# A change to a kernel

A Trainium2 kernel in Tile. Each change is traced through the code before it is run; then its result is given, and at the end why.

## The inputs

The reference program's inputs, by name, type and shape:

~~~text
L0_attn_a_x: float32 [4, 1024, 256]
L0_attn_a_W_dq: float32 [128, 256]
L0_attn_a_W_uq: float32 [256, 128]
L0_attn_a_W_dkv: float32 [128, 256]
L0_attn_a_W_uk: float32 [256, 128]
L0_attn_a_W_uv: float32 [256, 128]
L0_attn_a_W_o: float32 [256, 256]
L0_attn_b_conv_w: float32 [256, 4]
L0_attn_b_Wq: float32 [256, 128]
L0_attn_b_Wk: float32 [256, 128]
L0_attn_b_Wv: float32 [256, 256]
L0_attn_b_Wb: float32 [256, 4]
L0_attn_b_Wg: float32 [256, 256]
L0_attn_b_norm_w: float32 [64]
L0_attn_b_Wo: float32 [256, 256]
L0_ffn_wf: float32 [256, 256]
L0_ffn_uf: float32 [256, 256]
L0_ffn_bf: float32 [256]
L0_ffn_wi: float32 [256, 256]
L0_ffn_ui: float32 [256, 256]
L0_ffn_bi: float32 [256]
L0_ffn_wc: float32 [256, 256]
L0_ffn_uc: float32 [256, 256]
L0_ffn_bc: float32 [256]
L0_ffn_wo: float32 [256, 256]
L0_ffn_uo: float32 [256, 256]
L0_ffn_bo: float32 [256]
L0_ffn_in_c: float32 [256]
~~~

## The kernel

This version passes the check below. Parts that the changes do not touch are left out, as marked.

~~~python
import math
from contextlib import ExitStack
import concourse.bass as bass
import concourse.tile as tile
from concourse import mybir
from concourse.bass import ds
from concourse.masks import make_identity
from concourse._compat import with_exitstack
F32 = mybir.dt.float32
BF16 = mybir.dt.bfloat16
AF = mybir.ActivationFunctionType
ALU = mybir.AluOpType
AX = mybir.AxisListType
PSUM = bass.MemoryType.PSUM
P = 128
B, T, C = 4, 1024, 256
KC = C // P
NBP = B // 2
CH = 64
NCH = T // CH
EPS = 1e-5
NEG = -1e30
NH, HS = 16, 16
QL = KVL = 128
H, DK, DV = 4, 32, 64
# ... lines 26 to 45 stand in the diff
                nc.vector.tensor_scalar(
                    xn, x[:, g0 + i, :], mv[:, i, 0:1], rs[:, i : i + 1], ALU.subtract, ALU.mult
                )
                for kc in range(KC):
                    o = ps[:, kc, ci, :]
                    if off is not None:
                        o = ps[:, kc].rearrange("p b (c t) -> p b c t", c=2)[:, :, ci, :]
                    nc.tensor.transpose(o, xn[:, ds(kc * P, P)], k.ident)
            if off is None:
                nc.scalar.copy(dst[:, :, c : c + 2, :], ps)
            else:
                nc.scalar.copy(dst[:, :, :, ds(off + c * CH, 2 * CH)], ps)
# ... lines 58 to 69 stand in the diff
                eng = nc.sync if q == 0 else nc.scalar
                eng.dma_start(
                    out=xa[:, b, ds(4 * q, 4), :],
                    in_=x[b, ds(q * 512, 512), :].rearrange("(n p) d -> p n d", p=P),
                )
        wdqT = wp.tile([P, KC, QL], F32, name="wdqT")
# ... lines 76 to 86 stand in the diff
            wuk = pp.tile([P, KC, KVL], F32, name="wuk")
            wuv = pp.tile([P, KC, KVL], F32, name="wuv")
            woT = pp.tile([P, KC, C], F32, name="woT")
# ... lines 90 to 248 stand in the diff
        big = es.enter_context(tc.tile_pool(name="f_big", bufs=2))
        sm = es.enter_context(tc.tile_pool(name="f_sm", bufs=3))
        pps = es.enter_context(tc.tile_pool(name="f_ps", bufs=8, space=PSUM))
        xnT = []
        for bp in range(NBP):
            t = big.tile([P, KC, NCH, P], F32, tag="xnT", name="xnT")
            layer_norm_T(k, sm, pps, k.X[:, bp], 0, NCH, t)
            xnT.append(t)
        cur = big.tile([P, KC, T], F32, tag="c", name="c")
        for m in range(KC):
            nc.vector.tensor_copy(cur[:, m, :], f["in_c"][:, m : m + 1].broadcast_to([P, T]))
        cdup = big.tile([P, KC, NCH, 2, CH], F32, tag="cdup", name="cdup", bufs=1)
        for t in range(B):
            x = xnT[t // 2].rearrange("p k c (b t) -> p k c b t", b=2)[:, :, :, t % 2, :]
            last = t == B - 1
            new = None if last else big.tile([P, KC, T], F32, tag="c", name="c")
            for n in range(T // 512):
                cols, chunks = ds(n * 512, 512), ds(n * 8, 8)
                for m in range(KC):
                    act = []
                    for gate, fn in (("f", AF.Sigmoid), ("i", AF.Sigmoid), ("c", AF.Tanh)):
                        ps = pps.tile([P, 512], F32, tag="ps1", name="ps_gate")
                        for kc in range(KC):
                            nc.tensor.matmul(
                                ps, f["w" + gate][:, kc, ds(m * P, P)], x[:, kc, chunks, :],
                                start=kc == 0, stop=False,
                            )
                        for kc in range(KC):
                            nc.tensor.matmul(
                                ps, f["u" + gate][:, kc, ds(m * P, P)], cur[:, kc, cols],
                                start=False, stop=kc == KC - 1,
                            )
                        a = sm.tile([P, 512], F32, tag="g" + gate, name="gate")
                        nc.scalar.activation(a, ps, fn, bias=f["b" + gate][:, m : m + 1])
                        act.append(a)
                    nc.gpsimd.tensor_tensor(act[1], act[1], act[2], ALU.mult)
                    nc.vector.tensor_tensor(act[0], act[0], cur[:, m, cols], ALU.mult)
                    if last:
                        cd = cdup[:, m, chunks]
                        nc.vector.tensor_tensor(
                            cd[:, :, 0, :], act[0].rearrange("p (c t) -> p c t", t=CH),
                            act[1].rearrange("p (c t) -> p c t", t=CH), ALU.add,
                        )
                        nc.gpsimd.tensor_copy(cd[:, :, 1, :], cd[:, :, 0, :])
                    else:
                        nc.vector.tensor_tensor(new[:, m, cols], act[0], act[1], ALU.add)
            cur = new
        for c in range(NCH):
            ps = pps.tile([P, C], F32, tag="ps1", name="ps_e")
            for kc in range(KC):
                nc.tensor.matmul(ps, cdup[:, kc, c], f["uo"][:, kc, :], start=kc == 0, stop=kc == KC - 1)
            e = sm.tile([P, C], F32, tag="e", name="e")
            nc.vector.tensor_tensor(e, ps, f["bo"], ALU.add)
            for bp in range(NBP):
                ps = pps.tile([P, C], F32, tag="ps1", name="ps_h")
                for kc in range(KC):
                    nc.tensor.matmul(
                        ps, xnT[bp][:, kc, c], f["wo"][:, kc, :], start=kc == 0, stop=kc == KC - 1
                    )
                h = sm.tile([P, C], F32, tag="h", name="h")
                nc.vector.tensor_tensor(h, ps, e, ALU.add)
                nc.scalar.activation(h, h, AF.Tanh)
                xs = k.X[:, bp, c, :]
                nc.gpsimd.tensor_tensor(xs, xs, h, ALU.add)
            if out is not None and c % 4 == 3:
                store(k, out, c // 4)
def store(k, out, q):
    for bp in range(NBP):
        for b2 in range(2):
            k.nc.sync.dma_start(
                out=out[2 * bp + b2, ds(q * 4 * CH, 4 * CH), :].rearrange("(c t) d -> t c d", t=CH),
                in_=k.X[ds(b2 * CH, CH), bp, ds(4 * q, 4), :],
            )
def delta_net(k, w):
    nc, tc = k.nc, k.tc
    with ExitStack() as es:
        wp = es.enter_context(tc.tile_pool(name="d_w", bufs=1))
        big = es.enter_context(tc.tile_pool(name="d_big", bufs=1))
        sm = es.enter_context(tc.tile_pool(name="d_sm", bufs=2))
        kp = es.enter_context(tc.tile_pool(name="d_keep", bufs=3))
        pps = es.enter_context(tc.tile_pool(name="d_ps", bufs=6, space=PSUM))
        pst = es.enter_context(tc.tile_pool(name="d_state", bufs=1, space=PSUM))
        wa = wp.tile([P, KC, 512], F32, name="wa")
        wb = wp.tile([P, KC, C + H], F32, name="wb")
        wo = wp.tile([P, KC, C], F32, name="wo")
        cw = wp.tile([P, KC, 4], F32, name="cw")
        normw = wp.tile([P, DV], F32, name="normw")
        for dst, n in (
            (wa[:, :, 0:P], "Wq"), (wa[:, :, P : 2 * P], "Wk"), (wa[:, :, 2 * P :], "Wv"),
            (wb[:, :, 0:C], "Wg"), (wb[:, :, C:], "Wb"), (wo, "Wo"), (cw, "conv_w"),
        ):
            nc.sync.dma_start(out=dst, in_=w[n].rearrange("(k p) m -> p k m", p=P))
        nc.sync.dma_start(out=normw, in_=w["norm_w"].partition_broadcast(P))
        def select(ap, pattern, mul, base, op=ALU.is_ge, fill=0.0):
            nc.gpsimd.affine_select(
                out=ap, in_=ap, pattern=pattern, compare_op=op, fill=fill, base=base,
                channel_multiplier=mul,
            )
        m3 = wp.tile([P, 3, P], F32, name="m3")
# ... lines 348 to 351 left out
        nc.gpsimd.memset(m3[CH:P, 0, 0:CH], 0.0)
        nc.gpsimd.memset(m3[0:CH, 1:3, CH:P], 0.0)
        m2 = wp.tile([P, 2, P], F32, name="m2")
        nc.gpsimd.memset(m2, 0.0)
        select(m2[:, 0, :], [[-1, P]], 1, -1, ALU.not_equal, -1.0)
        select(m2[:, 1, :], [[1, P]], -1, -1, ALU.not_equal, -1.0)
# ... lines 358 to 361 left out
        for n in LEVELS:
            t = wp.tile([P, 2, CH], F32, name=f"ml{n}")
            nc.gpsimd.memset(t, 1.0)
            nb = CH // n
# ... lines 366 to 370 left out
        mbd = wp.tile([P, C], F32, name="mbd")
        nc.gpsimd.memset(mbd, 0.0)
        for h in range(H):
            nc.gpsimd.memset(mbd[ds(DK * h, DK), ds(DV * h, DV)], 1.0)
        zero = wp.tile([P, 512], F32, name="zero")
        nc.gpsimd.memset(zero, 0.0)
        ex = [wp.tile([P, 3, H, P], F32, name=f"ex{i}") for i in range(2)]
        for t in ex:
            nc.gpsimd.memset(t, 0.0)
        kx = [wp.tile([P, 2, P], F32, name=f"kx{i}") for i in range(4)]
# ... lines 381 to 383 left out
        for bp in range(NBP):
            t = pst.tile([P, 2, C], F32, name=f"st{bp}")
            nc.tensor.matmul(
                t.rearrange("p b d -> p (b d)"), zero[:, 0:P], zero, start=True, stop=True,
                skip_group_check=True,
            )
            st.append(t)
            sbd.append(wp.tile([P, 2, C], F32, name=f"sbd{bp}"))
        hist, hT = [], []
        for bp in range(NBP):
            t = wp.tile([P, KC, 2, 3], F32, name=f"hist{bp}")
            nc.gpsimd.memset(t, 0.0)
            hist.append(t)
            hT.append(big.tile([P, KC, NCH, 2, CH], F32, name=f"hT{bp}"))
        BL = 256
        def conv(bp, blk):
            xp = sm.tile([P, KC, 2, 3 + BL], F32, tag="xp", name="xp")
            nc.gpsimd.tensor_copy(xp[:, :, :, 0:3], hist[bp])
            layer_norm_T(k, sm, pps, k.X[:, bp], blk * BL // CH, (blk + 1) * BL // CH, xp, 3 - blk * BL)
            nc.gpsimd.tensor_copy(hist[bp], xp[:, :, :, BL:])
            for kc in range(KC):
                h = sm.tile([P, 2, BL], F32, tag="ch", name="ch")
                for i in range(4):
                    xs = xp[:, kc, :, ds(i, BL)]
                    if i == 0:
                        nc.vector.tensor_scalar(h, xs, cw[:, kc, 0:1], None, ALU.mult)
                    else:
                        nc.vector.scalar_tensor_tensor(
                            h, xs, cw[:, kc, i : i + 1], h, ALU.mult, ALU.add
                        )
                sg = sm.tile([P, 2, BL], F32, tag="csg", name="csg")
                nc.scalar.activation(sg, h, AF.Sigmoid)
                nc.gpsimd.tensor_tensor(
                    hT[bp][:, kc, ds(blk * BL // CH, BL // CH)].rearrange("p c b t -> p b c t"),
                    h.rearrange("p b (c t) -> p b c t", t=CH),
                    sg.rearrange("p b (c t) -> p b c t", t=CH), ALU.mult,
                )
        n_tile = 0
        def prepare(bp, c, r):
# ... lines 423 to 426 left out
            pa = pps.tile([P, 512], F32, tag="ps1", name="ps_qkv")
            for kc in range(KC):
                nc.tensor.matmul(pa, hT[bp][:, kc, c], wa[:, kc, :], start=kc == 0, stop=kc == KC - 1)
            pg = pps.tile([P, C + H], F32, tag="ps1", name="ps_gb")
            for kc in range(KC):
                nc.tensor.matmul(pg, hT[bp][:, kc, c], wb[:, kc, :], start=kc == 0, stop=kc == KC - 1)
            yield
            sg = sm.tile([P, C + H], F32, tag="sg", name="sg")
            nc.scalar.activation(sg, pg, AF.Sigmoid)
            beta = sg[:, C:]
            r.gs = kp.tile([P, H, DV], F32, tag="gs", name="gs")
            nc.vector.tensor_tensor(r.gs.rearrange("p h d -> p (h d)"), pg[:, 0:C], sg[:, 0:C], ALU.mult)
            nc.gpsimd.tensor_tensor(
                r.gs, r.gs, normw.unsqueeze(1).broadcast_to([P, H, DV]), ALU.mult
            )
            sq = sm.tile([P, 2 * H, DK], F32, tag="sq", name="sq")
            nc.scalar.activation(sq.rearrange("p h d -> p (h d)"), pa[:, 0 : 2 * P], AF.Square)
            rn = sm.tile([P, 2 * H], F32, tag="rn", name="rn")
            nc.vector.tensor_reduce(rn, sq, AX.X, ALU.add)
            nc.gpsimd.tensor_scalar(rn, rn, 1e-24, None, ALU.max)
            nc.gpsimd.tensor_tensor(rn, rn, k.mhalf, ALU.pow)
            qk = sm.tile([P, 3 * H, DK], F32, tag="qk", name="qk")
            nc.vector.tensor_tensor(
                qk[:, 0 : 2 * H, :], pa[:, 0 : 2 * P].rearrange("p (h d) -> p h d", d=DK),
                rn.unsqueeze(2).broadcast_to([P, 2 * H, DK]), ALU.mult,
            )
            kn = qk[:, H : 2 * H, :]
            nc.gpsimd.tensor_tensor(
                qk[:, 2 * H :, :], kn, beta.unsqueeze(2).broadcast_to([P, H, DK]), ALU.mult
            )
            for b2 in range(2):
                rows = ds(b2 * CH, CH)
                nc.gpsimd.tensor_copy(
                    kxt[rows, b2, :].rearrange("p (h d) -> p h d", d=DK), qk[rows, H : 2 * H, :]
                )
            r.vb = kp.tile([P, H, DV], F32, tag="vb", name="vb")
            nc.vector.tensor_tensor(
                r.vb, pa[:, 2 * P :].rearrange("p (h d) -> p h d", d=DV),
                beta.unsqueeze(2).broadcast_to([P, H, DV]), ALU.mult,
            )
            yield
            pt = pps.tile([P, 3, P], F32, tag="ps1", name="ps_qkT")
            for i in range(3):
                nc.tensor.transpose(pt[:, i, :], qk[:, ds(i * H, H), :], k.ident)
            r.qkT = kp.tile([P, 3, P], F32, tag="qkT", name="qkT")
            nc.scalar.copy(r.qkT, pt)
            for h in range(H):
                rows = ds(DK * h, DK)
                if h % 2:
                    nc.scalar.copy(e[rows, :, h, :], pt[rows, :, :])
                else:
                    nc.vector.tensor_copy(e[rows, :, h, :], pt[rows, :, :])
            yield
            aat = sm.tile([P, 2, H, P], F32, tag="aat", name="aat")
            r.pm = kp.tile([P, H, P], F32, tag="pm", name="pm")
            for i, (l, x, dst) in enumerate(((2, 1, aat[:, 0]), (1, 2, aat[:, 1]), (1, 0, r.pm))):
                ps = pps.tile([P, H, P], F32, tag="ps1", name="ps_a")
# ... lines 484 to 487 left out
                nc.vector.tensor_tensor(
                    dst, ps, m3[:, i, :].unsqueeze(1).broadcast_to([P, H, P]), ALU.mult
# ... lines 490 to 492 left out
            for s in range(2):
                nc.gpsimd.tensor_tensor(
                    t[:, s], aat[:, s], m2[:, s, :].unsqueeze(1).broadcast_to([P, H, P]), ALU.mult
                )
                nc.gpsimd.tensor_tensor(
                    t[:, s], t[:, s], k.ident.unsqueeze(1).broadcast_to([P, H, P]), ALU.add
                )
            for n in LEVELS:
                yield
# ... lines 502 to 504 left out
                py = pps.tile([P, 2, H, CH], F32, tag="ps1", name="ps_yz")
# ... lines 506 to 508 left out
                yz = sm.tile([P, 2, H, CH], F32, tag="yz", name="yz")
                nc.vector.tensor_tensor(
                    yz[:, s0:], py[:, s0:],
                    ml[n][:, s0:, :].unsqueeze(2).broadcast_to([P, len(sides), H, CH]), ALU.mult,
                )
                yield
                pw = pps.tile([P, 2, H, CH], F32, tag="ps1", name="ps_w")
# ... lines 516 to 522 left out
        def step(bp, c, r):
            first, last = c == 0, c == NCH - 1
            if first:
                z = r.vb.rearrange("p h d -> p (h d)")
            else:
                pz = pps.tile([P, C], F32, tag="ps1", name="ps_z")
                for b2 in range(2):
                    nc.tensor.matmul(
                        pz[ds(b2 * CH, CH), :], r.qkT[:, 2, ds(b2 * CH, CH)], sbd[bp][:, b2, :],
                        start=True, stop=True,
                    )
                z = sm.tile([P, C], F32, tag="z", name="z")
                nc.vector.tensor_tensor(z, r.vb.rearrange("p h d -> p (h d)"), pz, ALU.subtract)
            yield
            pu = pps.tile([P, C], F32, tag="ps1", name="ps_u")
            for h in range(H):
                nc.tensor.matmul(pu[:, ds(h * DV, DV)], r.t[:, 1, h, :], z[:, ds(h * DV, DV)], start=True, stop=True)
            u = sm.tile([P, C], F32, tag="u", name="u")
            nc.scalar.copy(u, pu)
            yield
            po = pps.tile([P, C], F32, tag="ps1", name="ps_o")
            if not first:
                for b2 in range(2):
                    nc.tensor.matmul(
                        po[ds(b2 * CH, CH), :], r.qkT[:, 0, ds(b2 * CH, CH)], sbd[bp][:, b2, :],
                        start=True, stop=False, skip_group_check=True,
                    )
            if not last:
                for b2 in range(2):
                    nc.tensor.matmul(
                        st[bp][:, b2, :], r.kx[:, b2, :], u, start=False, stop=True, skip_group_check=True
                    )
                nc.vector.tensor_tensor(
                    sbd[bp], st[bp], mbd.unsqueeze(1).broadcast_to([P, 2, C]), ALU.mult
                )
            for h in range(H):
                cols = ds(h * DV, DV)
                nc.tensor.matmul(
                    po[:, cols], r.pm[:, h, :], u[:, cols], start=first, stop=True, skip_group_check=True
                )
            yield
            pov = po.rearrange("p (h d) -> p h d", d=DV)
            sq = sm.tile([P, H, DV], F32, tag="osq", name="osq")
            nc.scalar.activation(sq, pov, AF.Square)
            ms = sm.tile([P, H], F32, tag="ms", name="ms")
            nc.vector.tensor_reduce(ms, sq, AX.X, ALU.add)
            nc.gpsimd.tensor_scalar(ms, ms, 1.0 / DV, EPS, ALU.mult, ALU.add)
            nc.gpsimd.tensor_tensor(ms, ms, k.mhalf[:, 0:H], ALU.pow)
            og = sm.tile([P, H, DV], F32, tag="og", name="og")
            nc.vector.tensor_tensor(og, pov, r.gs, ALU.mult)
            nc.gpsimd.tensor_tensor(og, og, ms.unsqueeze(2).broadcast_to([P, H, DV]), ALU.mult)
            yield
            pt = pps.tile([P, KC, P], F32, tag="ps1", name="ps_oT")
            for kc in range(KC):
                nc.tensor.transpose(pt[:, kc, :], og[:, ds(2 * kc, 2), :], k.ident)
            oT = sm.tile([P, KC, P], F32, tag="oT", name="oT")
            nc.scalar.copy(oT, pt)
            yield
            pf = pps.tile([P, C], F32, tag="ps1", name="ps_f")
            for kc in range(KC):
                nc.tensor.matmul(pf, oT[:, kc, :], wo[:, kc, :], start=kc == 0, stop=kc == KC - 1)
            xs = k.X[:, bp, c, :]
            nc.vector.tensor_tensor(xs, pf, xs, ALU.add)
        def in_turn(runs):
            while runs:
                runs = [g for g in runs if next(g, runs) is not runs]
        for bp in range(NBP):
            conv(bp, 0)
        tiles = [[Ctx() for _ in range(NCH)] for _ in range(NBP)]
        in_turn([prepare(bp, 0, tiles[bp][0]) for bp in range(NBP)])
        for c in range(NCH):
            runs = [step(bp, c, tiles[bp][c]) for bp in range(NBP)]
            if c + 1 < NCH:
                runs += [prepare(bp, c + 1, tiles[bp][c + 1]) for bp in range(NBP)]
            in_turn(runs)
# ... lines 598 to 601 left out
def model_kernel(ctx, tc, w, out):
    nc = tc.nc
    k = Ctx()
    k.nc, k.tc = nc, tc
    const = ctx.enter_context(tc.tile_pool(name="const", bufs=1))
    k.X = const.tile([P, NBP, NCH, C], F32, name="X")
    k.ident = const.tile([P, P], F32, name="ident")
    make_identity(nc, k.ident)
    k.mhalf = const.tile([P, 8], F32, name="mhalf")
    nc.gpsimd.memset(k.mhalf, -0.5)
    attention(k, w, w["x"])
    fw = ctx.enter_context(tc.tile_pool(name="ffn_w", bufs=1))
    f = {}
    for g in "fico":
        for a in "wu":
            t = fw.tile([P, KC, C], F32, name=f"ffn_{a}{g}")
            nc.sync.dma_start(out=t, in_=w[f"{a}{g}T"].rearrange("(k p) m -> p k m", p=P))
# ... lines 619 to 623 left out
    f["bo"] = fw.tile([P, C], F32, name="ffn_bo")
# ... lines 625 to 628 left out
_INS = [
# ... lines 630 to 654 left out
    ("woT", "L0_ffn_wo", True),
# ... lines 656 to 659 left out
def kernel(**inputs):
# ... lines 661 to 667 left out
    for name, of, transposed in _INS:
        a = _np.asarray(inputs[of])
        a = _np.ascontiguousarray(a.T if transposed else a)
# ... lines 671 to 674 left out
    out = nc.dram_tensor("out_0_dram", (B, T, C), F32, kind="ExternalOutput").ap()
# ... lines 676 to 679 left out
~~~

## The check

Each version is built for the chip and then run in the instruction-level simulator with its race detector on. The run must end, and the outputs must be finite and agree with the reference within bounds. A version can fail by a data race, a semaphore race, a deadlock, NaN or inf, wrong values, a read of memory that it has not written, or a refusal by the build. The simulator fills memory that was never written with NaN and refuses most reads of bytes that still belong to an earlier tile. Tile gives a tile its slot at its first write; tiles of one tag take their slots in the order in which the code first writes them, while other ready work may be reordered; a deadlock over slots is found when the kernel is built.

## Change 1, to the kernel above

~~~diff
--- before.py
+++ after.py
@@ -26,20 +26,21 @@
 LEVELS = (2, 4, 8, 16, 32)
 class Ctx:
     pass
-def layer_norm_T(k, pool, psp, x, c0, c1, dst, off=None):
+def layer_norm_T(k, pool, psp, x, c0, c1, dst, off=None, tag="ps1"):
     nc = k.nc
     for g0 in range(c0, c1, 4):
+        n = min(4, c1 - g0)
         stats = pool.tile([P, 4, 6], F32, tag="ln_stats", name="ln_stats")
         mv = pool.tile([P, 4, 2], F32, tag="ln_mv", name="ln_mv")
         rs = pool.tile([P, 4], F32, tag="ln_rs", name="ln_rs")
-        for ci in range(4):
+        for ci in range(n):
             nc.vector.bn_stats(stats[:, ci, :], x[:, g0 + ci, :])
             nc.vector.bn_aggr(mv[:, ci, :], stats[:, ci, :])
-        nc.gpsimd.tensor_scalar(rs, mv[:, :, 1], EPS, None, ALU.add)
-        nc.gpsimd.tensor_tensor(rs, rs, k.mhalf[:, 0:4], ALU.pow)
-        for cp in range(2):
+        nc.gpsimd.tensor_scalar(rs[:, :n], mv[:, :n, 1], EPS, None, ALU.add)
+        nc.gpsimd.tensor_tensor(rs[:, :n], rs[:, :n], k.mhalf[:, 0:n], ALU.pow)
+        for cp in range(n // 2):
             c = g0 + 2 * cp
-            ps = psp.tile([P, KC, 2, P], F32, tag="ps1", name="ln_ps")
+            ps = psp.tile([P, KC, 2, P], F32, tag=tag, name="ln_ps")
             for ci in range(2):
                 xn = pool.tile([P, C], F32, tag="ln_xn", name="ln_xn")
                 i = 2 * cp + ci
@@ -58,12 +59,15 @@
 def attention(k, w, x):
     nc, tc = k.nc, k.tc
     NT = T // P
+    NG = NH // 4
+    ROW = 16
     with ExitStack() as es:
         wp = es.enter_context(tc.tile_pool(name="a_w", bufs=1))
         big = es.enter_context(tc.tile_pool(name="a_big", bufs=2))
-        sm = es.enter_context(tc.tile_pool(name="a_sm", bufs=3))
-        pps = es.enter_context(tc.tile_pool(name="a_ps1", bufs=1, space=PSUM))
-        pbig = es.enter_context(tc.tile_pool(name="a_ps2", bufs=2, space=PSUM))
+        sm = es.enter_context(tc.tile_pool(name="a_sm", bufs=2))
+        pms = es.enter_context(tc.tile_pool(name="a_psm", bufs=1, space=PSUM))
+        pys = es.enter_context(tc.tile_pool(name="a_psy", bufs=1, space=PSUM))
+        pss = es.enter_context(tc.tile_pool(name="a_pss", bufs=6, space=PSUM))
         xa = wp.tile([P, B, NT, C], F32, name="xa")
         for b in range(B):
             for q in range(2):
@@ -76,11 +80,31 @@
         wdkvT = wp.tile([P, KC, KVL], F32, name="wdkvT")
         nc.sync.dma_start(out=wdqT, in_=w["W_dqT"].rearrange("(k p) m -> p k m", p=P))
         nc.sync.dma_start(out=wdkvT, in_=w["W_dkvT"].rearrange("(k p) m -> p k m", p=P))
-        nh = wp.tile([P, NH, KVL], F32, name="nh")
+        wq = wp.tile([P, NG, 4, 32], F32, name="wq")
+        wk = wp.tile([P, NG, 4, 32], F32, name="wk")
         ve = wp.tile([P, C], F32, name="ve")
-        identb = wp.tile([P, P], BF16, name="identb")
-        nc.vector.tensor_copy(identb, k.ident)
-        mb = wp.tile([P, P], BF16, name="mb")
+        nc.gpsimd.memset(wq, 0.0)
+        nc.gpsimd.memset(wk, 0.0)
+        kb = wp.tile([P, 1], F32, name="kb")
+        nc.gpsimd.memset(kb, 0.0)
+        for j in range(4):
+            nc.gpsimd.affine_select(
+                out=kb, in_=kb, compare_op=ALU.not_equal, fill=-1.0, base=-(32 * j + ROW),
+                pattern=[[0, 1]], channel_multiplier=1,
+            )
+        mask = wp.tile([P, 512], F32, name="mask")
+        nc.gpsimd.memset(mask, 0.0)
+        nc.gpsimd.affine_select(
+            out=mask[:, 384:], in_=mask[:, 384:], compare_op=ALU.is_ge, fill=NEG, base=0,
+            pattern=[[-1, P]], channel_multiplier=1,
+        )
+        mx = [wp.tile([P, 4, 4, 32], F32, name=f"mx{i}") for i in range(2)]
+        for t in mx:
+            nc.gpsimd.memset(t, 0.0)
+        vb = [wp.tile([P, NT, NH, 32], F32, name=f"vb{i}") for i in range(2)]
+        for t in vb:
+            nc.gpsimd.memset(t, 0.0)
+            nc.gpsimd.memset(t[:, :, :, ROW : ROW + 1], 1.0)
         with tc.tile_pool(name="a_prep", bufs=1) as pp:
             wdq = pp.tile([P, C], F32, name="wdq")
             wuq = pp.tile([P, KC, QL], F32, name="wuq")
@@ -90,159 +114,204 @@
             nc.scalar.dma_start(out=wdq, in_=w["W_dq"])
             for t, n in ((wuq, "W_uq"), (wuk, "W_uk"), (wuv, "W_uv"), (woT, "W_oT")):
                 nc.scalar.dma_start(out=t, in_=w[n].rearrange("(k p) m -> p k m", p=P))
-            mf = pp.tile([P, P], F32, name="mf")
-            nc.gpsimd.memset(mf, 0.0)
-            nc.gpsimd.affine_select(
-                out=mf, in_=mf, compare_op=ALU.is_ge, fill=NEG, base=0,
-                pattern=[[-1, P]], channel_multiplier=1,
-            )
-            nc.vector.tensor_copy(mb, mf)
-            mh = pp.tile([P, 8, KVL], F32, name="mh")
-            nc.gpsimd.memset(mh, 1.0)
-            for mul, base in ((1, 0), (-1, HS - 1)):
-                nc.gpsimd.affine_select(
-                    out=mh, in_=mh, compare_op=ALU.is_ge, fill=0.0, base=base,
-                    pattern=[[-HS * mul, 8], [0, KVL]], channel_multiplier=mul,
-                )
+            ps = pss.tile([P, KC, P], F32, tag="s", name="ps_wq")
+            for kc in range(KC):
+                nc.tensor.transpose(ps[:, kc, :], wuq[:, kc, :], k.ident)
+            nc.scalar.activation(
+                wq[:, :, :, 0:HS], ps.rearrange("p k (g j d) -> p (k g) j d", j=4, d=HS),
+                AF.Copy, scale=1.0 / math.sqrt(HS),
+            )
             p1 = pp.tile([P, KVL], F32, name="p1")
-            ps = pps.tile([P, 512], F32, tag="ps1", name="ps_p1")
-            for kc in range(KC):
-                nc.tensor.matmul(ps[:, :KVL], wuq[:, kc, :], wuk[:, kc, :], start=kc == 0, stop=kc == KC - 1)
-            nc.vector.tensor_copy(p1, ps[:, :KVL])
-            for kc in range(KC):
-                ps = pps.tile([P, 512], F32, tag="ps1", name="ps_ke")
-                nc.tensor.matmul(ps[:, :KVL], wdq[:, ds(kc * P, P)], p1, start=True, stop=True)
-                kex = pp.tile([P, 8, KVL], F32, tag=f"kex{kc}", name="kex")
-                nc.vector.tensor_tensor(
-                    kex, mh, ps[:, :KVL].unsqueeze(1).broadcast_to([P, 8, KVL]), ALU.mult
-                )
-                for n in range(2):
-                    ps = pbig.tile([P, 2, 512], F32, tag="ps2", name="ps_nh")
-                    nc.tensor.matmul(
-                        ps[:, 0, :], wuq[:, kc, :], kex[:, ds(4 * n, 4), :].rearrange("p h l -> p (h l)"),
-                        start=True, stop=True,
-                    )
-                    nc.scalar.activation(
-                        nh[:, ds(8 * kc + 4 * n, 4), :].rearrange("p h l -> p (h l)"), ps[:, 0, :],
-                        AF.Copy, scale=1.0 / math.sqrt(HS),
-                    )
-            ps = pps.tile([P, 512], F32, tag="ps1", name="ps_ve")
-            for kc in range(KC):
-                nc.tensor.matmul(ps[:, :C], wuv[:, kc, :], woT[:, kc, :], start=kc == 0, stop=kc == KC - 1)
-            nc.vector.tensor_copy(ve, ps[:, :C])
+            ps = pss.tile([P, KVL], F32, tag="s", name="ps_p1")
+            for kc in range(KC):
+                nc.tensor.matmul(ps, wuq[:, kc, :], wuk[:, kc, :], start=kc == 0, stop=kc == KC - 1)
+            nc.vector.tensor_copy(p1, ps)
+            ps = pss.tile([P, C], F32, tag="s", name="ps_ke")
+            nc.tensor.matmul(ps, p1, wdq, start=True, stop=True)
+            nc.vector.tensor_copy(
+                wk[:, :, :, 0:HS], ps.rearrange("p (g j d) -> p g j d", j=4, d=HS)
+            )
+            ps = pss.tile([P, C], F32, tag="s", name="ps_ve")
+            for kc in range(KC):
+                nc.tensor.matmul(ps, wuv[:, kc, :], woT[:, kc, :], start=kc == 0, stop=kc == KC - 1)
+            nc.vector.tensor_copy(ve, ps)
+        lat = {}
         def latents(b):
-            xnT = big.tile([P, KC, NT, P], F32, tag="xnT", name="xnT")
-            layer_norm_T(k, sm, pps, xa[:, b], 0, NT, xnT)
+            xnT = big.tile([P, KC, NT, P], F32, tag="xnT", name="xnT", bufs=1)
             qd = big.tile([P, T], F32, tag="qd", name="qd")
             ckv = big.tile([P, T], F32, tag="ckv", name="ckv")
-            v = big.tile([P, NT, C], F32, tag="v", name="v")
-            for n in range(T // 512):
-                for dst, wt in ((qd, wdqT), (ckv, wdkvT)):
-                    ps = pps.tile([P, 512], F32, tag="ps1", name="ps_lat")
-                    for kc in range(KC):
+            lat[b] = qd, ckv
+            v = vb[b % 2]
+            def project(n, dst, wt):
+                ps = pms.tile([P, 512], F32, tag="m", name="ps_lat")
+                for kc in range(KC):
+                    nc.tensor.matmul(
+                        ps, wt[:, kc, :], xnT[:, kc, ds(4 * n, 4), :].rearrange("p n t -> p (n t)"),
+                        start=kc == 0, stop=kc == KC - 1,
+                    )
+                nc.scalar.copy(dst[:, ds(n * 512, 512)], ps)
+            def values_of(j):
+                ps = pms.tile([P, 2, C], F32, tag="m", name="ps_v")
+                for i in range(2):
+                    nc.tensor.matmul(ps[:, i, :], ckv[:, ds((j + i) * P, P)], ve, start=True, stop=True)
+                nc.scalar.copy(
+                    v[:, ds(j, 2), :, 0:HS], ps.rearrange("p n (h d) -> p n h d", d=HS)
+                )
+            out = []
+            for n in range(2):
+                for i in range(0, 4, 2):
+                    c = 4 * n + i
+                    out.append(lambda c=c: layer_norm_T(k, sm, pms, xa[:, b], c, c + 2, xnT, tag="m"))
+                out.append(lambda n=n: project(n, ckv, wdkvT))
+                out.append(lambda n=n: project(n, qd, wdqT))
+                for j in range(4 * n, 4 * n + 4, 2):
+                    out.append(lambda j=j: values_of(j))
+            return out
+        units = [Ctx() for _ in range(B * NG)]
+        for i, u in enumerate(units):
+            u.b, u.g = divmod(i, NG)
+        def features(u):
+            u.k = big.tile([P, T], F32, tag="k", name="k", bufs=3)
+            u.q = big.tile([P, T], F32, tag="q", name="q")
+            qd, ckv = lat[u.b]
+            def make(dst, wt, src, n):
+                ps = pms.tile([P, 512], F32, tag="m", name="ps_qk")
+                nc.tensor.matmul(
+                    ps, wt[:, u.g].rearrange("p j r -> p (j r)"), src[:, ds(n * 512, 512)],
+                    start=True, stop=True,
+                )
+                if dst is u.k:
+                    nc.scalar.activation(dst[:, ds(n * 512, 512)], ps, AF.Identity, bias=kb)
+                else:
+                    nc.scalar.copy(dst[:, ds(n * 512, 512)], ps)
+            return [
+                lambda a=a, n=n: make(*a, n) for n in range(2) for a in ((u.k, wk, ckv), (u.q, wq, qd))
+            ]
+        def greatest(u):
+            u.qa = big.tile([P, T], F32, tag="qa", name="qa")
+            for qt in range(NT):
+                m = mx[qt // 4]
+                wd = (qt + 1) * P
+                m0 = None
+                for c in range(0, wd, 512):
+                    n = min(512, wd - c)
+                    last = c + n == wd
+                    if not last:
+                        m0 = sm.tile([P, 4], F32, tag="m0", name="m0")
+                    for j in range(4):
+                        rows = ds(32 * j, 32)
+                        ps = pss.tile([P, 512], F32, tag="s", name="ps_s")
                         nc.tensor.matmul(
-                            ps, wt[:, kc, :], xnT[:, kc, ds(4 * n, 4), :].rearrange("p n t -> p (n t)"),
-                            start=kc == 0, stop=kc == KC - 1,
+                            ps[:, :n], u.q[rows, ds(qt * P, P)], u.k[rows, ds(c, n)], start=True, stop=True
                         )
-                    nc.vector.tensor_copy(dst[:, ds(n * 512, 512)], ps)
-                for j in range(0, 4, 2):
-                    ps = pps.tile([P, 2, C], F32, tag="ps1", name="ps_v")
+                        if last:
+                            junk = sm.tile([P, 512], BF16, tag="junk", name="junk")
+                            nc.vector.tensor_tensor_reduce(
+                                out=junk[:, :n], in0=ps[:, :n], in1=mask[:, 512 - n :], scale=1.0,
+                                scalar=-3e38 if m0 is None else m0[:, j : j + 1], op0=ALU.add,
+                                op1=ALU.max, accum_out=m[:, qt % 4, j, ROW : ROW + 1],
+                            )
+                        else:
+                            nc.vector.tensor_reduce(m0[:, j : j + 1], ps[:, :n], AX.X, ALU.max)
+                    if last and qt % 4 == 3:
+                        pt = pms.tile([P, 512], F32, tag="m", name="ps_mx")
+                        for i in range(4):
+                            nc.tensor.transpose(
+                                pt[:, ds(i * P, P)], m[:, i].rearrange("p j r -> p (j r)"), k.ident
+                            )
+                        cols = ds(qt // 4 * 512, 512)
+                        nc.vector.tensor_tensor(u.qa[:, cols], pt, u.q[:, cols], ALU.add)
+                    yield
+        waiting = []
+        def values(u, half, kt, p, q0, y):
+            last = kt == 4 * half + 3
+            for j in range(4):
+                nc.tensor.matmul(
+                    y[ds(32 * j, 32), q0:], vb[u.b % 2][:, kt, 4 * u.g + j, :], p[:, j, q0:],
+                    start=kt == 0, stop=last,
+                )
+            if not last:
+                return
+            ys = sm.tile([P, 512], F32, tag="ys", name="ys")
+            nc.scalar.copy(ys, y)
+            pt = pms.tile([P, 4, 4, 32], F32, tag="m", name="ps_yT")
+            for i in range(4):
+                nc.tensor.transpose(
+                    pt[:, i].rearrange("p j r -> p (j r)"), ys[:, ds(i * P, P)], k.ident
+                )
+            rec = sm.tile([P, 4, 4], F32, tag="rec", name="rec")
+            nc.vector.reciprocal(rec, pt[:, :, :, ROW])
+            yt = sm.tile([P, 4, 4, HS], F32, tag="yt", name="yt")
+            nc.vector.tensor_tensor(
+                yt, pt[:, :, :, 0:HS], rec.unsqueeze(3).broadcast_to([P, 4, 4, HS]), ALU.mult
+            )
+            xs = xa[:, u.b, ds(4 * half, 4), ds(u.g * 4 * HS, 4 * HS)]
+            nc.gpsimd.tensor_tensor(xs, xs, yt.rearrange("p n j d -> p n (j d)"), ALU.add)
+            if u.g == NG - 1:
+                for qt in range(4 * half, 4 * half + 4):
                     for i in range(2):
+                        nc.sync.dma_start(
+                            out=k.X[ds(u.b % 2 * CH, CH), u.b // 2, 2 * qt + i, :],
+                            in_=xa[ds(i * CH, CH), u.b, qt, :],
+                        )
+        def attend(u):
+            for half in range(2):
+                y = None
+                for kt in range(4 * half + 4):
+                    q0 = max(0, kt * P - half * 512)
+                    n = 512 - q0
+                    p = sm.tile([P, 4, 512], F32, tag="p", name="p", bufs=4)
+                    for j in range(4):
+                        rows = ds(32 * j, 32)
+                        ps = pss.tile([P, 512], F32, tag="s", name="ps_sT")
                         nc.tensor.matmul(
-                            ps[:, i, :], ckv[:, ds((4 * n + j + i) * P, P)], ve, start=True, stop=True
+                            ps[:, :n], u.k[rows, ds(kt * P, P)], u.qa[rows, ds(half * 512 + q0, n)],
+                            start=True, stop=True,
                         )
-                    nc.vector.tensor_copy(v[:, ds(4 * n + j, 2), :], ps)
-            return qd, ckv, v
-        load = {"vector": 0.0, "scalar": 0.0}
-        def evac(out, in_, n):
-            if load["vector"] < load["scalar"]:
-                load["vector"] += 64 + n
-                nc.vector.tensor_copy(out, in_)
-            else:
-                load["scalar"] += 64 + 0.8 * n
-                nc.scalar.copy(out, in_)
-        def scores(tl, h):
-            it = Ctx()
-            it.tl, it.h = tl, h
-            wd = (tl.qt + 1) * P
-            ps = pbig.tile([P, T], F32, tag="ps2", name="ps_s")
-            for n in range(0, wd, 512):
-                wn = min(512, wd - n)
-                last = n + wn == wd
-                nc.tensor.matmul(
-                    ps[:, ds(n, wn)], tl.ql[:, h, :], tl.ckv[:, ds(n, wn)], start=True, stop=not last
-                )
-            nc.tensor.matmul(ps[:, ds(tl.qt * P, P)], identb, mb, start=False, stop=True)
-            nm = sm.tile([P, 1], F32, tag="nm", name="nm")
-            nc.vector.tensor_reduce(nm, ps[:, :wd], AX.X, ALU.max, negate=True)
-            it.p = sm.tile([P, T], F32, tag="p", name="p", bufs=4)
-            load["vector"] += 64 + wd
-            load["scalar"] += 128 + 0.8 * wd
-            nc.scalar.activation(
-                it.p[:, :wd], ps[:, :wd], AF.Exp, bias=nm, accum_out=tl.sums[:, h : h + 1]
-            )
-            return it
-        def turn(it):
-            n = it.tl.qt + 1
-            it.pt = sm.tile([P, NT, P], F32, tag="pt", name="pt")
-            for j in range(0, n, 4):
-                m = min(4, n - j)
-                ps = pbig.tile([P, 4, P], F32, tag="ps_t", name="ps_t")
-                for i in range(m):
-                    nc.tensor.transpose(ps[:, i, :], it.p[:, ds((j + i) * P, P)], k.ident)
-                evac(it.pt[:, ds(j, m), :], ps[:, :m, :], m * P)
-        def values(it):
-            tl, cols = it.tl, ds(it.h * HS, HS)
-            for j in range(tl.qt + 1):
-                nc.tensor.matmul(
-                    tl.y[:, cols], it.pt[:, j, :], tl.v[:, j, cols], start=j == 0, stop=j == tl.qt
-                )
-            if it.h == NH - 1:
-                rec = sm.tile([P, NH], F32, tag="rec", name="rec")
-                nc.vector.reciprocal(rec, tl.sums)
-                xs = xa[:, tl.b, tl.qt, :]
-                yt = sm.tile([P, NH, HS], F32, tag="yt", name="yt")
-                nc.vector.tensor_tensor(
-                    yt, tl.y.rearrange("p (h d) -> p h d", d=HS),
-                    rec.unsqueeze(2).broadcast_to([P, NH, HS]), ALU.mult,
-                )
-                nc.gpsimd.tensor_tensor(xs, xs, yt.rearrange("p h d -> p (h d)"), ALU.add)
-                for i in range(2):
-                    nc.sync.dma_start(
-                        out=k.X[ds(tl.b % 2 * CH, CH), tl.b // 2, 2 * tl.qt + i, :],
-                        in_=xa[ds(i * CH, CH), tl.b, tl.qt, :],
-                    )
-        nxt = latents(0)
-        scored, turned = [], []
-        def advance(new):
-            if turned:
-                values(turned.pop(0))
-            if len(scored) == 2 or (scored and new is None):
-                turned.append(scored.pop(0))
-                turn(turned[-1])
-            if new is not None:
-                scored.append(new)
-        for b in range(B):
-            qd, ckv, v = nxt
-            for qt in range(NT):
-                tl = Ctx()
-                tl.b, tl.qt, tl.ckv, tl.v = b, qt, ckv, v
-                tl.ql = sm.tile([P, NH, P], F32, tag="ql", name="ql", bufs=2)
-                for h in range(0, NH, 4):
-                    ps = pps.tile([P, 4, P], F32, tag="ps1", name="ps_ql")
-                    for i in range(4):
-                        nc.tensor.matmul(
-                            ps[:, i, :], nh[:, h + i, :], qd[:, ds(qt * P, P)], start=True, stop=True
+                        nc.scalar.activation(p[:, j, q0:], ps[:, :n], AF.Exp)
+                    if kt >= 4 * half:
+                        d = p[:, :, ds(q0, P)]
+                        nc.gpsimd.affine_select(
+                            out=d, in_=d, compare_op=ALU.is_ge, fill=0.0, base=0,
+                            pattern=[[0, 4], [1, P]], channel_multiplier=-1,
                         )
-                    evac(tl.ql[:, ds(h, 4), :], ps, 4 * P)
-                tl.sums = sm.tile([P, NH], F32, tag="sums", name="sums")
-                tl.y = pps.tile([P, C], F32, tag="ps_y", name="ps_y")
-                for h in range(NH):
-                    advance(scores(tl, h))
-                if qt == NT - 3 and b + 1 < B:
-                    nxt = latents(b + 1)
-        while scored or turned:
-            advance(None)
+                    if len(waiting) == 2:
+                        values(*waiting.pop(0))
+                    if y is None:
+                        y = pys.tile([P, 512], F32, tag="y", name="ps_y")
+                    waiting.append((u, half, kt, p, q0, y))
+                    yield
+        STEPS = 12
+        for f in latents(0) + features(units[0]) + features(units[1]):
+            f()
+        for _ in greatest(units[0]):
+            pass
+        lats = []
+        for i, u in enumerate(units):
+            back = []
+            if u.g == 0 and u.b + 1 < B:
+                lats = latents(u.b + 1)
+                back += lats[: len(lats) // 2]
+            if u.g == 1 and u.b + 1 < B:
+                back += lats[len(lats) // 2 :]
+            if i + 2 < len(units):
+                back += features(units[i + 2])
+            runs = [attend(u)]
+            if i + 1 < len(units):
+                runs.insert(0, greatest(units[i + 1]))
+            done = 0
+            for step in range(STEPS):
+                for r in runs:
+                    next(r)
+                upto = len(back) * (step + 1) // STEPS
+                for f in back[done:upto]:
+                    f()
+                done = upto
+            for r in runs:
+                for _ in r:
+                    pass
+        while waiting:
+            values(*waiting.pop(0))
 def ffn(k, f, out=None):
     nc, tc = k.nc, k.tc
     with ExitStack() as es:
~~~

### Trace

1. Hunks in the diff's order.
 - `layer_norm_T`: gains `tag`, and group size `n = min(4, c1 - g0)`; tiles `ln_stats`, `ln_mv`, `ln_rs`, `ln_ps`.
 - `attention` pools: `sm` goes to 2 buffers; PSUM becomes `a_psm` (1), `a_psy` (1), `a_pss` (6).
 - Constants: `wq`, `wk`, `kb`, `mask`, `mx`, `vb` replace `nh`, `identb`, `mb`.
 - Prep: `mf`, `mh`, `kex` go; `wq`, `wk`, `ve` are built through tag "s".
 - `latents`, `features`, `greatest`, `values`, `attend` and the unit loop replace the old score, transpose and value stages.

2. PSUM space: "m" has [P,512] fp32 (2 KiB), `ln_ps` is 2\*2\*128 words (2 KiB), "y" 2 KiB, "s" 2 KiB. That is 1+1+6 = 8 banks, exactly the eight that exist.

3. SBUF in bytes.
 - const: 32768 + 512 + 32 = 33312.
 - `wp`: xa 32768, wdqT and wdkvT 2048, wq and wk 4096, ve 1024, kb 32, mask 2048, mx 4096, vb 2\*16384 = 32768. Sum 78880.
 - `big`: xnT 8192, qd 8192, ckv 8192, k 12288, q 8192, qa 8192. Sum 53248.
 - `sm`: LN 192+64+64+2048, m0 64, junk 2048, p 32768, ys 4096, rec 128, yt 2048. Sum 43520.
 - Total 208960, against about 208 KiB (212992): 4032 spare.
 - `a_prep` holds 1024+3072+2048+512 = 6656 more. Were it to coexist with every slot, the total would be 215616, over by 2624. However, Tile gives a slot at first write, and `with tc.tile_pool(name="a_prep", bufs=1) as pp:` ends before `latents` is called, so `big` and `sm` tiles are first written after it in program order. Whether the builder reserves whole pools at once is not visible. This stays as a residual risk.

4. Layer norm with two chunks. `layer_norm_T(k, sm, pms, xa[:, b], c, c + 2, xnT, tag="m")` gives n = 2: stats 0 and 1, `mv[:, :2, 1]`, `rs[:, :2]`, one `cp`, writing `dst[:, :, c:c+2, :]`. `conv` passes four chunks, so n = 4 as before. Only written columns are read.

5. Weights. `ps` for `wq` holds the transposed `wuq`; "p k (g j d) -> p (k g) j d" has 128 = 2\*4\*16, so (k g) = 4 = NG. `matmul(ps, p1, wdq)` yields p1.T @ wdq, [KVL, C], the transpose of the old `wdq`-by-`p1` product. So q·k per head equals the old `nh` form, with the scale on `wq`. Columns 16..31 are zero from the memsets.

6. Does the maximum get subtracted properly? `kb` is -1 where p = 32j + 16, so `u.k` row 16 of each head is -1; `u.q` row 16 is 0. `mx[..., ROW]` holds each query's maximum, its other columns zero. Transposed and added, `qa` row 16 is the maximum, and the product gives s - max. In `greatest`, `mask[:, 512 - n :]` puts the triangle (p - x >= 0 kept) on the last 128 keys. For qt = 0, n = 128; qt = 3, n = 512; qt = 4, c = 0 fills `m0`, then n = 128 ends it with `m0` as start value; qt = 7, n = 512 twice. All bytes have writers.

7. Is the vector reduction legal? in0 is PSUM, in1 SBUF, so only one PSUM tensor input. `junk` is BF16 but lies in SBUF, and `accum_out` is fp32 under `max`, so no low-precision sum is formed. -1e30 and -3e38 are finite. The Trainium skill does not give this builder call's signature.

8. `attend`. Half 0: q0 = 0, 128, 256, 384. Half 1: q0 = 0 for kt 0..4, then 128, 256, 384 for kt 5..7. Exp writes `p[:, j, q0:]`; the select keeps query x >= key p on the diagonal block, which starts at q0; the matmul reads `p[:, j, q0:]`, so the unwritten left part is never read. Unmasked future scores pass exp first, but are then filled with 0; overflow would need a score about 88 above the row's maximum.

9. Four accumulation groups in one "y" bank: does `start=kt == 0` for j = 1 wipe j = 0? Outputs are `y[ds(32 * j, 32), ...]` with 32 stationary columns, one quadrant each. The Trainium skill's PSUM page says `first_mm` clears per bank × written quadrants, so groups in different quadrants are independent. At kt = 0, q0 = 0, so all 512 columns start; later narrower ones add. The old kernel likewise ended a wide group with a 128-column matmul.

10. Row tiles at 32j, 96 included, are legal positions in the Trainium skill's TensorE page. Different row tiles of one tiling mode must not write one bank and quadrant together; each score has its own "s" tile, and two live tiles share no bank. That suspicion falls away.

11. Generator counts. `attend` yields 4 + 8 = 12. The `yield` in `greatest` sits inside the `c` loop: qt 0..3 give 4, qt 4..7 give 8, total 12. `STEPS = 12` calls `next` exactly twelve times, so no StopIteration arises.

12. Slots.
 - `k` (3): during unit i, i is attended, i+1 scanned, i+2 written; i-1's scores are already issued.
 - `q` (2): unit i's `q` was last read in `greatest(i)`, one unit earlier.
 - `qa` (2): i read, i+1 written.
 - `p` (4): two waiting plus the current one.
 - `y` (1): at half 1, kt = 1 the pop runs half 0's last values and `nc.scalar.copy(ys, y)`; kt = 2 pops the new half's first write. The earlier `tile()` call takes no slot.
 - "m" (1): every user evacuates before the next is first written.
 No cycle appears.

13. `vb[b % 2]`: could the next batch's values overwrite slots still awaiting `values`? Unit (b,0) has `back` of 6 + 4 = 10. Steps 0 and 1 pop the two leftovers of batch b-1; `values_of` is entry 4, run at step 5. The write comes later in program order, and Tile orders it. `features` of (b+1,0) runs at (b,2), after both `lats` halves at g = 0 and 1. `qd` and `ckv` have two buffers, and batch b-1's last reader ran in its g = 1 unit.

14. Output. Row 16 of y is the sum, from the 1.0 column of `vb`; `pt[:, :, :, ROW]` is divided out, and `xs` covers columns g\*64..+64. The store runs only at g = 3, after the other groups' adds to that half. Batch b's layer norm reads `xa` before any of its adds.

15. Weighing: no certain fault was found. The riskiest new accesses are the shared "y" bank, closed by the quadrant rule with `y[ds(32 * j, 32), q0:]`, and SBUF space, which fits unless the prep pool coexists with everything. A build refusal is the likeliest failure; the forecast is a pass.

Verdict before the run: it passes the check (chance of passing: 78 in 100).

### Result

The version was refused by the build.

~~~text
ValueError: Not enough space for pool "a_prep" with 6.5 kb per partition, max_allocated=0 in MemoryType.SB. There was 3.78125 kb per partition left
  Pool allocated at kernel.py:108
  line 746, in kernel: model_kernel(tc, args, out)
~~~

## Trying a fix

Step 3 named this risk: `a_prep` needs 6.5 kb (6656), but 3.78125 kb remains because the open `big` and `sm` pools are reserved whole. The new pool contents set it off. Opening both after the `with` block, which never uses them, lets them reuse its space and changes no buffer.

~~~diff
--- before.py
+++ after.py
@@ -64,6 +64,4 @@
     with ExitStack() as es:
         wp = es.enter_context(tc.tile_pool(name="a_w", bufs=1))
-        big = es.enter_context(tc.tile_pool(name="a_big", bufs=2))
-        sm = es.enter_context(tc.tile_pool(name="a_sm", bufs=2))
         pms = es.enter_context(tc.tile_pool(name="a_psm", bufs=1, space=PSUM))
         pys = es.enter_context(tc.tile_pool(name="a_psy", bufs=1, space=PSUM))
@@ -136,4 +134,6 @@
                 nc.tensor.matmul(ps, wuv[:, kc, :], woT[:, kc, :], start=kc == 0, stop=kc == KC - 1)
             nc.vector.tensor_copy(ve, ps)
+        big = es.enter_context(tc.tile_pool(name="a_big", bufs=2))
+        sm = es.enter_context(tc.tile_pool(name="a_sm", bufs=2))
         lat = {}
         def latents(b):
~~~

During preparation only `const`, `wp` and `a_prep` hold SBUF, 118848 bytes by step 3's sums. Afterwards `big` and `sm` fit with the 3.78125 kb that the message reports left. The `big` pool now overlaps the preparation tiles, so its tiles wait for those tiles' last uses, all earlier in program order, and no cycle forms. A later fault, such as one in the four groups of the "y" bank, could have been hidden; the traced counts and slots make a pass likely. Chance of passing: 85 in 100.

The patched version produced NaN or inf.

~~~text
NonfiniteError: dt.float32@ps_sT_516_set:[[512, 128], [1, 512]]_acted has 173 nonfinite elements, 0.26397705078125%
~~~

### A second try, on top of the first

The space refusal is gone, and a value fault that it hid shows: 173 nonfinite elements from an activation on the 512-wide `ps_sT`. The number 516 is taken as part of the tile's name. `greatest` adds the triangle before taking each query's maximum, so that maximum leaves out later keys. `attend` then forms score minus maximum for the whole diagonal block and runs `nc.scalar.activation(p[:, j, q0:], ps[:, :n], AF.Exp)` before `affine_select`. A later key more than about 88 above the maximum likely becomes inf; the removed code masked before Exp. A repair must bound those scores first. The block is always `ps[:, :P]` when `kt >= 4 * half`, and a ceiling of 80 leaves permitted scores, at most about zero, untouched.

~~~diff
--- before.py
+++ after.py
@@ -269,4 +269,6 @@
                             start=True, stop=True,
                         )
+                        if kt >= 4 * half:
+                            nc.vector.tensor_scalar(ps[:, :P], ps[:, :P], 80.0, None, ALU.min)
                         nc.scalar.activation(p[:, j, q0:], ps[:, :n], AF.Exp)
                     if kt >= 4 * half:
~~~

Exp of 80 is about 5.5e34, finite in fp32, and the following select fills those entries with 0. Blocks without the diagonal hold only permitted keys, so they need no ceiling. The added VectorE operation has one fp32 PSUM input and writes fp32 in place, with Tile ordering it between matmul and Exp; no slot is added. The remaining risk is that the nonfinite values came from a wrong maximum, such as an ignored `m0` start value, or that later values differ. Chance of passing: 82 in 100.

The patched version passed the check.

The run confirms both repairs together: the pools fit, and the ceiling in `attend` removes the nonfinite values. The wrong maximum that the forecast feared did not show. The patched version was not run on a chip. The patch cures both faults. Every entry that the ceiling changes is one that the select then fills with 0, so the ceiling keeps the intermediate exponential finite, and neither run shows that an inf there would have reached the outputs. It gives up any overlap of preparation with the first `big` tiles, and adds a VectorE operation per head on diagonal blocks. The fourth `p` buffer was another place to save space.

## Why change 1 failed

Two rules decide the case. By the first message and the pool sums, a nested pool must fit beside the full size of the open ones, including tiles not written until after it closes. The kernel before the change left that room.

The second fault is one of values. A maximum over permitted keys bounds only permitted scores, so a mask applied after `AF.Exp` comes too late to keep the exponential finite. `affine_select` fills the later keys with 0, but the check had already found nonfinite values in the activation's output. Before the change, the matmul of `identb` and `mb` put the mask into the scores in PSUM, ahead of both the maximum and the exponential, so the exponential of a masked score came out as 0.

On a chip. The build refuses this version, so no program exists and nothing reaches a chip.

The trace in hindsight. Step 3 went wrong. It formed both totals, then set the result aside because "`big` and `sm` tiles are first written after it in program order". That carried the rule for slots inside a pool over to the space of whole pools, although the step itself said that whether the builder reserves whole pools at once "is not visible". The pool sums recount correctly; the message has 160 bytes less room than they give.

The printed code showed the nesting: `big` and `sm` are entered on `es` before `with tc.tile_pool(name="a_prep", bufs=1) as pp:`, and stay open through it. With a sum above the limit under that reading, the refusal deserved to be the forecast.

Step 8 named the condition for overflow, "a score about 88 above the row's maximum", and went on as if the later fill settled it. Nothing printed bounds a later key's score against that maximum. Step 15 did not carry this overflow forward as a risk, and the first run that got past the build met it.

Step 12 had already counted three `p` tiles in use, so the fourth buffer was visible slack.

To carry over. When a change grows tiles or buffer counts in pools that stay open around a nested temporary pool, add the nested pool to the full size of every open pool, whatever the order of first writes. When a mask moves behind an exponential, show what bounds the masked scores first.
